# A change to a kernel

A Trainium2 kernel in raw Bass. Each change is traced through the code before it is run; then its result is given, and at the end why.

## The inputs

From the reference program:

~~~python
kernel_name = 'mk_decoder_preln_d1_seqx_r8_5bb291'
~~~

The reference program's inputs, by name, type and shape:

~~~text
x: float32 [8, 256, 128]
ctx_1024: float32 [8, 256, 128]
L0_attn_norm_w: float32 [128]
L0_attn_Wq: float32 [128, 1024]
L0_attn_Wkv: float32 [128, 2048]
L0_attn_Wout: float32 [1024, 128]
L0_attn_Wg: float32 [128, 16]
L0_ffn_Wg: float32 [128, 12]
L0_ffn_Wup: float32 [12, 128, 512]
L0_ffn_bup: float32 [12, 512]
L0_ffn_Wdown: float32 [12, 512, 128]
L0_ffn_bdown: float32 [12, 128]
~~~

## The kernel

This version passes the check below. Parts that the changes do not touch are left out, as marked.

~~~python
from contextlib import ExitStack
import numpy as np
import concourse.bass as bass
from concourse import mybir
F32 = mybir.dt.float32
F32R = mybir.dt.float32r
BF16 = mybir.dt.bfloat16
I32 = mybir.dt.int32
ALU = mybir.AluOpType
ACT = mybir.ActivationFunctionType
AX = mybir.AxisListType
P = 128
B, S, D = 8, 256, 128
T = S // P
NT = B * T
H, DH = 16, 64
PAIRS = H // 2
# ... lines 18 to 23 left out
N = B * S
# ... lines 25 to 32 left out
PAD = S + SLOTS
# ... lines 34 to 45 left out
def retention_tables():
    half = RD // 2
    base = (np.arange(0, RD, 2, dtype=np.float32) + np.float32(0.4 * RD)) / np.float32(1.4 * RD)
    pos = np.arange(S, dtype=np.float32)
    scale = base[None, :] ** (pos / np.float32(512.0))[:, None]
# ... lines 51 to 53 left out
    decay = gamma.astype(np.float64)[None, :] ** np.arange(S)[:, None]
    sign = np.tile([-1.0, 1.0], half)
    out = []
    for s, g in ((scale, decay), (1.0 / scale, 1.0 / decay)):
        for f, w in ((np.cos(angle), np.ones(RD)), (np.sin(angle), sign)):
            t = np.repeat(f.astype(np.float64) * s, 2, axis=1) * w
            out.append((g[:, :, None] * t[:, None, :]).reshape(S, RH * RD))
    return np.stack(out).reshape(4, T, P, D).transpose(2, 0, 1, 3).astype(np.float32).copy()
def bc(ap, dim, n):
    shape = list(ap.shape)
    return ap.unsqueeze(dim).broadcast_to(shape[:dim] + [n] + shape[dim:])
def decoder(nc, x, ctx, norm_w, wq, wkv, wout, wg, f_wg, f_wup, f_bup, f_wdown, f_bdown, tables, out):
    with ExitStack() as stack:
        def sb(name, shape, dt=F32):
            return stack.enter_context(nc.sbuf_tensor(name, shape, dt))
        def bank(name):
            return stack.enter_context(nc.psum_tensor(name, [P, 512], F32))
        def sem(name):
            return stack.enter_context(nc.semaphore(name))
        x_all = sb("x_all", [P, NT, D])
        wq_sb = sb("wq_sb", [P, H * DH])
        wkv_sb = sb("wkv_sb", [P, 2 * H * DH])
        wout_sb = sb("wout_sb", [P, PAIRS, D])
        wg_sb = sb("wg_sb", [P, H])
        fwg_sb = sb("fwg_sb", [P, E])
        normw_sb = sb("normw_sb", [P, 1])
        tab = sb("tab", [P, 4, T, D])
        bup_sb = sb("bup_sb", [P, E, HC])
        bup_rows = sb("bup_rows", [E * HC, P])
        w3_all = sb("w3_all", [P, NT, TOPK])
        wT = sb("wT", [P, 2, 2, P])
        a_sb = sb("a_sb", [P, H, P])
        a_hi = sb("a_hi", [P, H, P], F32R)
        a_lo = sb("a_lo", [P, H, P], F32R)
        wv_hi = sb("wv_hi", [P, H * DH], F32R)
# ... lines 89 to 94 stand in the diff
        ident16 = sb("ident16", [P, P], BF16)
        mask16 = sb("mask16", [P, 2, P], BF16)
        tri = sb("tri", [P, P])
        ones = sb("ones", [P, P])
        st6 = sb("st6", [P, NT, 6])
        mv = sb("mv", [P, NT, 2])
        rs1 = sb("rs1", [P, NT])
        r_ln = sb("r_ln", [P, NT])
        ms = sb("ms", [P, NT])
        nwt = sb("nwt", [P, NT])
# ... lines 105 to 111 stand in the diff
        v_sb = sb("v_sb", [P, T, H, VW])
        mx = sb("mx", [P, 2, 2, 2])
        nmx = sb("nmx", [P, 2, 2, 2])
        p_sb = sb("p_sb", [P, 2, 2, BLOCKS * P])
        pT = sb("pT", [P, 2, 2, BLOCKS * P])
        rr = sb("rr", [P, T, 2])
        rg = sb("rg", [P, T, 2])
        o_sb = sb("o_sb", [P, 2, T, P])
        oT = sb("oT", [P, PAIRS, T, P])
        x1b = sb("x1b", [P, T, D])
        x2b = sb("x2b", [P, T, D])
        bst = sb("bst", [P, T, 6])
        bmv = sb("bmv", [P, T, 2])
        brs = sb("brs", [P, T])
        brs3 = sb("brs3", [P, T])
        xn2 = sb("xn2", [P, T, D])
        xc3 = sb("xc3", [P, T, D])
        xn3 = sb("xn3", [P, T, D])
        xn3T = sb("xn3T", [P, S])
        ctx_b = sb("ctx_b", [P, T, D])
        kq1 = sb("kq1", [P, T, D])
        kq2 = sb("kq2", [P, T, D])
        kt = sb("kt", [P, T, D])
        qt = sb("qt", [P, T, D])
        kv = sb("kv", [P, T, 2, HALF])
        sum4 = sb("sum4", [P, HALF // RD, 4])
# ... lines 138 to 190 left out
        y3 = [a[:, 0:TOPK * FOUT * D].rearrange("p (k n d) -> p k n d", k=TOPK, n=FOUT) for a in (
            wkv_sb, a_sb[:, :, :].rearrange("p h d -> p (h d)"),
            p_sb[:, :, :, :].rearrange("p a h k -> p (a h k)"), pT[:, :, :, :].rearrange("p a h k -> p (a h k)"))]
        spare = sb("spare", [P, 1])
        spare_p = sb("spare_p", [P, 4])
        s1 = [bank("s1_even"), bank("s1_odd")]
        s0 = bank("s0")
        zb = bank("zb")
        tb = [bank("tb_a"), bank("tb_b")]
        ob = bank("ob")
        xb = bank("xb")
        pair_bank = [s1, [zb, ob]]
        ld_x, ld_w, ld_wo, ld_c, ld_ctx, stored = (
            sem(n) for n in ("ld_x", "ld_w", "ld_wo", "ld_c", "ld_ctx", "stored"))
        ld_e = [sem(f"ld_e{u}") for u in range(DEPTH)]
        ld_b = [sem(f"ld_b{u}") for u in range(DEPTH)]
        scattered = [sem(f"scattered{u}") for u in range(DEPTH)]
        dispatched, padded, ld_y = sem("dispatched"), sem("padded"), [sem(f"ld_y{c}") for c in range(NT // FOUT)]
        consts = sem("consts")
        consts_v = sem("consts_v")
        tables_ready = sem("tables_ready")
        pw_T, pw_A, aw_T, aw_A = sem("pw_T"), sem("pw_A"), sem("aw_T"), sem("aw_A")
        stat1 = sem("stat1")
        pe_S, pe_T, pe_PV, pe_OT, pe_Z, pe_XT, pe_G, pe_V, pe_OUT, pe_RET, pe_XN, pe_LG = (
            sem(n) for n in ("pe_S", "pe_T", "pe_PV", "pe_OT", "pe_Z", "pe_XT", "pe_G", "pe_V", "pe_OUT",
                             "pe_RET", "pe_XN", "pe_LG"))
# ... lines 217 to 224 stand in the diff
        f_T, f_xg, f_up, f_gelu, f_dn, f_y, f_out = (
            sem(n) for n in ("f_T", "f_xg", "f_up", "f_gelu", "f_dn", "f_y", "f_out"))
        xs = nc.dram_tensor("tokens_by_expert", (ROWS, ROW), F32, kind="Internal").ap()
        ys = nc.dram_tensor("results_by_token", (TOPK * N, D), F32, kind="Internal").ap()
        def at(b, per, k):
            if isinstance(b, tuple):
                return b[0] * per + (b[1] * per + k)
            return b * per + k
        def wait(eng, s, value):
            if not isinstance(value, int) or value > 0:
                eng.wait_ge(s, value)
        def back(b):
            return (b[0], b[1] - 1) if isinstance(b, tuple) else b - 1
        def after(b):
            return (b[0], b[1] + 1) if isinstance(b, tuple) else b + 1
        def tile_of(b, t):
            return (b[0] * T + (b[1] * T + t)) if isinstance(b, tuple) else b * T + t
        def lagged(cur, prev, s, lag):
            b = cur if s >= lag else prev
            if b is None:
                return None
            return b, (s - lag) % PAIRS
        block = stack.enter_context(nc.Block())
        @block.sync
        def _(sp):
            sp.dma_start(x_all[:, :, :], x.rearrange("b (t p) d -> p (b t) d", p=P)).then_inc(ld_x, 16)
            sp.dma_start(wq_sb[:, :], wq).then_inc(ld_w, 16)
            sp.dma_start(wkv_sb[:, :], wkv).then_inc(ld_w, 16)
            sp.dma_start(normw_sb[:, :], norm_w.rearrange("(p a) -> p a", a=1)).then_inc(ld_c, 16)
            sp.dma_start(tab[:, :, :, :], tables).then_inc(ld_c, 16)
            sp.dma_start(wg_sb[:, :], wg).then_inc(ld_c, 16)
# ... lines 256 to 269 left out
            def load(g):
                for u in range(DEPTH):
                    t = (g[0] * DEPTH + (g[1] * DEPTH + u)) if isinstance(g, tuple) else g * DEPTH + u
                    wait(sp, f_y, at(back(g), DEPTH, u + 1) if g != 0 else 0)
# ... lines 274 to 297 left out
        def _(pool):
            pool.memset(ident[:, :], 0.0).then_inc(p_chain, 1)
# ... lines 300 to 314 left out
            for m in (ident, ident16):
# ... lines 316 to 338 left out
            def outer(b):
                pool.wait_ge(ld_ctx, at(b, 16, 16))
                wait(pool, pe_RET, at(b, 4, 0))
# ... lines 342 to 366 left out
            def pack(b):
                pool.wait_ge(v_xn3, at(b, 1, 1))
                wait(pool, dispatched, at(b, 16 * T * TOPK, 16))
# ... lines 370 to 387 left out
                pool.tensor_copy(x_all[:, bass.ds(tile_of(b, 0), T), :], x2b[:, :, :]).then_inc(p_keep, 1)
            outer(0)
            with pool.Fori(0, B - 1) as i:
                queries((i, 0))
                retained((i, 0))
                keep((i, 0))
                pack((i, 0))
                outer((i, 1))
                dispatch((i, 0))
            queries(B - 1)
            retained(B - 1)
            keep(B - 1)
            pack(B - 1)
            dispatch(B - 1)
            def send(g):
                for u in range(DEPTH):
                    pool.wait_ge(p_cell, at(g, DEPTH, u + 1))
                    pool.wait_ge(f_y, at(g, DEPTH, u + 1))
                    carry(3).then_inc(p_cell, 1)
                    for a in range(HALVES):
                        pool.indirect_dma_start(
                            out=ys, out_offset=bass.IndirectOffsetOnAxis(ap=row_i[:, u, a:a + 1], axis=0),
                            in_=y_sb[:, u, a, :], in_offset=None,
                            bounds_check=TOPK * N - 1, oob_is_err=False).then_inc(scattered[u], 16)
            with pool.Fori(0, GROUPS) as i:
# ... lines 413 to 421 stand in the diff
                    ins = act.activation(a_hi[:, 2 * s + h, :], pair_bank[s % 2][h][:, 0:P], ACT.Copy)
                ins.then_inc(aw_A, 1)
            act.wait_ge(pw_A, PAIRS + 1)
            act.activation(bup_sb[:, :, :].rearrange("p e c -> p (e c)"), s0[:, 0:E * HC], ACT.Copy).then_inc(aw_A, 1)
            act.wait_ge(ld_w, 32)
            act.activation(wv_hi[:, :], wkv_sb[:, H * DH:], ACT.Copy).then_inc(a_hi_wv, 1)
# ... lines 428 to 435 stand in the diff
            def probs(b, s):
                act.wait_ge(v_nm, at(b, PAIRS, s + 1))
                w = s % 2
                for h in range(2):
                    act.activation(p_sb[:, w, h, 0:P], s0[:, h * P:(h + 1) * P], ACT.Exp,
                                   bias=nmx[:, w, 0, h:h + 1], scale=SCALE)
                    ins = act.activation(p_sb[:, w, h, P:3 * P], s1[w][:, h * S:(h + 1) * S], ACT.Exp,
                                         bias=nmx[:, w, 1, h:h + 1], scale=SCALE)
                ins.then_inc(a_P, 1)
            def pT_out(b, s):
                act.wait_ge(pe_T, at(b, PAIRS, s + 1))
                for h in range(2):
                    ins = act.activation(pT[:, s % 2, h, :], tb[h][:, 0:BLOCKS * P], ACT.Copy)
                ins.then_inc(a_PT, 1)
            def oT_out(b, s):
                act.wait_ge(pe_OT, at(b, PAIRS, s + 1))
                act.activation(oT[:, s, :, :].rearrange("p t i -> p (t i)"), zb[:, 0:S], ACT.Copy).then_inc(a_oT, 1)
            def v_out(b, n, src, t, half):
# ... lines 454 to 461 stand in the diff
                    pT_out(*w)
                if cur is not None:
# ... lines 464 to 487 stand in the diff
                for s in range(PAIRS):
                    step((i, 1), (i, 0), (i, 2), s)
            for s in range(PAIRS):
                step(B - 1, B - 2, None, s)
            for s in range(PAIRS):
                step(None, B - 1, None, s)
            def gelu(g, u):
                act.wait_ge(ld_b[u], at(g, 32, 32))
                for j in range(2):
                    act.wait_ge(f_up, at(g, 2 * DEPTH, 2 * u + j + 1))
                    for m in range(2):
                        n = 2 * j + m
                        ins = act.activation(hT[:, u % 2, n, :], (s1, tb)[u % 2][j][:, m * SLOTS:(m + 1) * SLOTS],
                                             ACT.Gelu, bias=bup_now[:, u, n:n + 1])
                    ins.then_inc(f_gelu, 1)
            def biases(g, u):
                t = (g[0] * DEPTH + (g[1] * DEPTH + u)) if isinstance(g, tuple) else g * DEPTH + u
                if g != 0:
                    act.wait_ge(f_y, at(back(g), DEPTH, u + 1))
                e = act.value_load(plan[0:1, 1, bass.ds(t, 1)], min_val=0, max_val=E - 1)
                act.dma_start(bup_now[:, u, :], bup_sb[:, bass.ds(e, 1), :].rearrange("p a c -> p (a c)")).then_inc(ld_b[u], 16)
                act.dma_start(bdn_now[:, u, :], f_bdown[bass.ds(e, 1), :].broadcast_to([P, D])).then_inc(ld_b[u], 16)
            def tiles(g, last):
                for u in range(DEPTH):
                    gelu(g, u)
                    if u + AHEAD < DEPTH:
                        biases(g, u + AHEAD)
                    elif not last:
                        biases(after(g), u + AHEAD - DEPTH)
            act.wait_ge(v_plan, 1)
            for u in range(AHEAD):
                biases(0, u)
            tiles(0, False)
            with act.Fori(0, GROUPS - 2) as i:
                tiles((i, 1), False)
            tiles(GROUPS - 1, True)
        @block.tensor
# ... lines 525 to 539 stand in the diff
                                    start=True, stop=True)
                ins.then_inc(pw_A, 1)
            pe.wait_ge(aw_A, PAIRS)
            pe.wait_ge(consts_v, 5)
            pe.wait_ge(ld_c, 48)
            pe.wait_ge(ld_wo, 48)
            pe.transpose(s0[:, 0:E * HC], bup_rows[:, :], ident[0:E * HC, 0:E * HC]).then_inc(pw_A, 1)
# ... lines 547 to 566 stand in the diff
                if s == 3:
# ... lines 568 to 577 stand in the diff
                s0v = s0[:, 0:S].rearrange("p (h j) -> p h j", h=2)
                split_product(s1v, (xT_hi[:, P:2 * P], xT_lo[:, P:2 * P]), (z_hi[:, :, :], z_lo[:, :, :]), False)
                pe.matmul(s1v[:, :, P:2 * P], ident16[:, :], mask16[:, :, :], start=False, stop=True, skip_group_check=True)
                wait(pe, a_P, at(b, PAIRS, s))
                split_product(s0v, (xT_hi[:, 0:P], xT_lo[:, 0:P]), (z_hi[:, :, 0:P], z_lo[:, :, 0:P]), False)
                pe.matmul(s0v, ident16[:, :], mask16[:, :, :], start=False, stop=True, skip_group_check=True).then_inc(pe_S, 1)
            def turn(b, s):
                pe.wait_ge(a_P, at(b, PAIRS, s + 1))
                wait(pe, a_PT, at(b, PAIRS, s))
                if s == 1:
                    pe.wait_ge(v_V, at(b, 2, 2))
                    pe.wait_ge(a_V, at(b, 2, 2))
                for h in range(2):
                    for k in range(BLOCKS):
                        ins = pe.transpose(tb[h][:, k * P:(k + 1) * P], p_sb[:, s % 2, h, k * P:(k + 1) * P], ident[:, :])
                ins.then_inc(pe_T, 1)
            def weigh(b, s):
                pe.wait_ge(a_PT, at(b, PAIRS, s + 1))
                wait(pe, v_norm, at(b, PAIRS, s))
                if s == 0:
                    pe.wait_ge(v_V, at(b, 2, 2))
                    pe.wait_ge(a_V, at(b, 2, 2))
                for h in range(2):
                    for qt_, blocks in ((0, (0,)), (1, (1, 2))):
                        for n, k in enumerate(blocks):
                            c = (qt_ * 2 + h) * VW
                            ins = pe.matmul(ob[:, c:c + VW], pT[:, s % 2, h, k * P:(k + 1) * P],
                                            v_sb[:, n, 2 * s + h, :], start=(n == 0), stop=(n == len(blocks) - 1))
                ins.then_inc(pe_PV, 1)
            def o_turn(b, s, z_out_of):
                pe.wait_ge(v_norm, at(b, PAIRS, s + 1))
                wait(pe, v_z, z_out_of)
                wait(pe, a_oT, at(b, PAIRS, s))
                for t in range(T):
                    ins = pe.transpose(zb[:, t * P:(t + 1) * P], o_sb[:, s % 2, t, :], ident[:, :])
                ins.then_inc(pe_OT, 1)
            def gates(b, prev):
# ... lines 615 to 621 stand in the diff
                if b == 0:
                    pe.wait_ge(v_split, 3)
                plan = ((xb, 0, 0), (zb, 1, 1), (tb[0], 0, 1), (tb[1], 1, 0))
                for n, (dst, t, half) in enumerate(plan):
                    if n == 1:
                        pe.wait_ge(v_z, at(b, PAIRS, 3))
                        if prev is not None:
                            pe.wait_ge(a_oT, at(prev, PAIRS, 7))
                    if n == 2:
                        pe.wait_ge(a_PT, at(b, PAIRS, 1))
                    c, k = slice(t * P, (t + 1) * P), slice(half * 512, half * 512 + 512)
                    split_product(dst[:, :], (xT_hi[:, c], xT_lo[:, c]), (wv_hi[:, k], wv_lo[:, k]), True).then_inc(pe_V, 1)
            def project(cur, b, pairs):
                if cur is not None:
                    pe.wait_ge(a_V, at(cur, 2, 1))
                pe.wait_ge(a_oT, at(b, PAIRS, pairs[-1] + 1))
                for t in range(T):
                    for s in pairs:
                        ins = pe.matmul(xb[:, t * P:(t + 1) * P], oT[:, s, t, :], wout_sb[:, s, :],
                                        start=(t == 0 and s == 0), stop=(s == PAIRS - 1), skip_group_check=True)
                return ins
            def state(b, t, half):
                n = 2 * t + half
                if n == 0:
                    pe.wait_ge(v_x1, at(b, 1, 1))
                    pe.wait_ge(p_kv, at(b, 1, 1))
                else:
                    pe.wait_ge(v_ret, at(b, 4, n))
                if t:
                    pe.matmul(xb[:, :], ones[:, :], kv[:, 0, half, :], start=True, stop=False)
                pe.matmul(xb[:, :], tri[:, :], kv[:, t, half, :], start=(t == 0), stop=True).then_inc(pe_RET, 1)
            def ffn_in(b):
                pe.wait_ge(v_xc3, at(b, 1, 1))
                pe.wait_ge(v_ret, at(b, 4, 4))
                for t in range(T):
                    ins = pe.transpose(xb[:, t * P:(t + 1) * P], xc3[:, t, :], ident[:, :])
                ins.then_inc(pe_XN, 1)
            def logits(b):
                pe.wait_ge(a_xn3T, at(b, 1, 1))
                for t in range(T):
                    ins = pe.matmul(xb[:, t * E:(t + 1) * E], xn3T[:, t * P:(t + 1) * P], fwg_sb[:, :], start=True, stop=True)
                ins.then_inc(pe_LG, 1)
            def counts(b):
                pe.wait_ge(v_hit, at(b, 1, 1))
                o = [xb[:, 64 + n * E:64 + (n + 1) * E] for n in range(3)]
                pe.matmul(o[0], tri16[:, :], hit16[:, 0, :], start=True, stop=True)
                pe.matmul(o[1], ones16[:, :], hit16[:, 0, :], start=True, stop=False)
                pe.matmul(o[1], tri16[:, :], hit16[:, 1, :], start=False, stop=True)
                pe.matmul(o[2], ones16[:, :], hit16[:, 0, :], start=True, stop=False)
                pe.matmul(o[2], ones16[:, :], hit16[:, 1, :], start=False, stop=True).then_inc(pe_CNT, 1)
# ... lines 672 to 679 stand in the diff
                    if s in (4, 5):
                        state(prev, s - 4, 0)
# ... lines 682 to 691 stand in the diff
                    logits(prev)
# ... lines 693 to 720 stand in the diff
                for s in range(PAIRS):
                    step((i, 1), (i, 0), (i, 2), s)
            for s in range(PAIRS):
                step(B - 1, B - 2, None, s)
            for s in range(PAIRS):
                step(None, B - 1, None, s)
            def turn_tokens(g, u):
                pe.wait_ge(ld_e[u], at(g, 16 * 3, 16 * 3))
                wait(pe, f_xg, at(g, DEPTH, u - 1))
                for a in range(HALVES):
                    ins = pe.transpose((xb, s0)[u % 2][:, a * P:(a + 1) * P], xg[:, u, a, 0:D], ident[:, :])
                ins.then_inc(f_T, 1)
            def up(g, u):
                pe.wait_ge(f_xg, at(g, DEPTH, u + 1))
                wait(pe, f_gelu, at(g, 2 * DEPTH, 2 * (u - 1)))
                for n in range(HC):
                    ins = pe.matmul((s1, tb)[u % 2][n // 2][:, (n % 2) * SLOTS:(n % 2 + 1) * SLOTS],
                                    wup_sb[:, u, n * P:(n + 1) * P], xgT[:, u % 2, :], start=True, stop=True)
                    if n % 2:
                        ins.then_inc(f_up, 1)
            def down(g, u):
                pe.wait_ge(f_gelu, at(g, 2 * DEPTH, 2 * (u + 1)))
                wait(pe, f_y, at(g, DEPTH, u - 1))
                for a in range(HALVES):
                    for n in range(HC):
                        ins = pe.matmul((zb, ob)[u % 2][:, a * D:(a + 1) * D], hT[:, u % 2, n, a * P:(a + 1) * P],
                                        wdn_sb[:, u, n, :], start=(n == 0), stop=(n == HC - 1))
                ins.then_inc(f_dn, 1)
            def tiles(g, first, last):
                for u in range(DEPTH):
                    if u < DEPTH - 1:
                        turn_tokens(g, u + 1)
                    elif not last:
# ... lines 754 to 757 left out
                    elif not first:
                        down(back(g), DEPTH - 1)
# ... lines 760 to 766 left out
        def _(dve):
# ... lines 768 to 796 left out
            link1(dve.tensor_tensor(ms[:, :], r_ln[:, :], r_ln[:, :], ALU.mult))
            link1(dve.tensor_tensor(rs1[:, :], ms[:, :], mv[:, :, 1], ALU.mult))
            link1(dve.tensor_scalar(ms[:, :], rs1[:, :], RMS_EPS, None, ALU.add))
            rsqrt(link1, ms[:, :], ms[:, :], NT)
            link1(dve.tensor_tensor(rs1[:, :], ms[:, :], r_ln[:, :], ALU.mult))
            CHAIN = 66
            sent = [0]
            def chain(i=None):
                def link(ins, carry=False):
                    sent[0] += 1
                    ins.then_inc(v_chain, 1)
                    dve.wait_ge(v_chain, sent[0] if i is None else i * CHAIN + sent[0])
                    if carry:
                        dve.memset(spare[:, :], 0.0)
                return link
            def norm_in(b):
                wait(dve, pe_XT, at(b, 1, 0))
                for t in range(T):
                    n = tile_of(b, t)
                    ins = dve.tensor_scalar(xrn[:, t, :], x_all[:, bass.ds(n, 1), :].rearrange("p a d -> p (a d)"),
                                            mv[:, bass.ds(n, 1), 0], rs1[:, bass.ds(n, 1)], ALU.subtract, ALU.mult)
                ins.then_inc(v_xrn, 1)
            def maxima(b, s, link):
                dve.wait_ge(pe_S, at(b, PAIRS, s + 1))
                w = s % 2
                dve.tensor_reduce(mx[:, w, 0, :], s0[:, 0:S].rearrange("p (h j) -> p h j", h=2), AX.X, ALU.max)
# ... lines 823 to 830 stand in the diff
                                  ALU.subtract).then_inc(v_z, 1)
            def normalise(b, s, link):
                if s == 0:
                    dve.wait_ge(a_ge, at(b, 1, 1))
                    link(dve.tensor_scalar(gate1[:, :, :], gexp[:, :, :], 1.0, None, ALU.add))
                    link(dve.reciprocal(gate[:, :, :], gate1[:, :, :]))
                dve.wait_ge(pe_PV, at(b, PAIRS, s + 1))
                o = ob[:, 0:4 * VW].rearrange("p (t h v) -> p t h v", t=T, h=2)
                link(dve.reciprocal(rr[:, :, :], o[:, :, :, DH]))
                link(dve.tensor_tensor(rg[:, :, :], rr[:, :, :], gate[:, :, 2 * s:2 * s + 2], ALU.mult))
                dve.tensor_tensor(o_sb[:, s % 2, :, :].rearrange("p t (h v) -> p t h v", h=2), o[:, :, :, 0:DH],
                                  bc(rg[:, :, :], 3, DH), ALU.mult).then_inc(v_norm, 1)
            def v_out(b, n, src, t, half):
                dve.wait_ge(pe_V, at(b, 4, n))
                dve.tensor_copy(v_sb[:, t, half * 8:half * 8 + 8, 0:DH], src[:, :].rearrange("p (h d) -> p h d", h=8)).then_inc(v_V, 1)
            def centre(link, src, dst):
                for t in range(T):
                    ins = dve.bn_stats(bst[:, t, :], src[:, t, :])
                link(ins, carry=True)
                for t in range(T):
                    ins = dve.bn_aggr(bmv[:, t, :], bst[:, t, :])
                link(ins)
                for t in range(T):
                    ins = dve.tensor_scalar(dst[:, t, :], src[:, t, :], bmv[:, t, 0:1], None, ALU.subtract)
                return ins
# ... lines 856 to 858 left out
            def first_residual(b, link):
                dve.wait_ge(pe_OUT, at(b, 1, 1))
                ins = dve.tensor_tensor(x1b[:, :, :], x_all[:, bass.ds(tile_of(b, 0), T), :],
                                        xb[:, 0:S].rearrange("p (t d) -> p t d", t=T), ALU.add)
# ... lines 863 to 865 left out
            def read_state(b, t, half):
                n = 2 * t + half
                dve.wait_ge(pe_RET, at(b, 4, n + 1))
                if n == 0:
                    dve.wait_ge(p_q, at(b, 1, 1))
                if n >= 2:
                    dve.wait_ge(p_ret, at(b, 4, n - 1))
                q = qt[:, t, half * 64:(half + 1) * 64].rearrange("p (h d) -> p h d", h=8)
                dve.tensor_tensor(prod[:, half, :].rearrange("p (h e d) -> p h e d", h=8, e=RD),
                                  xb[:, :].rearrange("p (h d e) -> p h e d", h=8, d=RD),
                                  bc(q, 2, RD), ALU.mult).then_inc(v_ret, 1)
# ... lines 877 to 887 left out
            def route_a(b, link):
                dve.wait_ge(pe_LG, at(b, 1, 1))
                dve.tensor_tensor(lg[:, :, 0:E], xb[:, 0:T * E].rearrange("p (t e) -> p t e", t=T),
# ... lines 891 to 896 left out
                dve.tensor_tensor(dl[:, :, :], lg[:, :, 0:E], bc(top[:, :, 0], 2, E), ALU.subtract).then_inc(v_dl, 1)
# ... lines 898 to 903 left out
            def route_b(b, link):
                dve.wait_ge(a_el, at(b, 1, 1))
                link(dve.tensor_tensor(hw[:, :, :], hit[:, :, :], el[:, :, :], ALU.mult))
                link(dve.tensor_reduce(es[:, :], hw[:, :, :], AX.X, ALU.add))
                link(dve.reciprocal(er[:, :], es[:, :]))
                dve.tensor_tensor(cwb[:, :, :], hw[:, :, :], bc(er[:, :], 2, E), ALU.mult)
                dve.wait_ge(pe_CNT, at(b, 1, 1))
                link(dve.tensor_tensor(place[:, :, :], xb[:, 64:64 + T * E].rearrange("p (t e) -> p t e", t=T),
                                       bc(filled[:, :], 1, T), ALU.add))
                dve.tensor_tensor(slot1[:, :, :], place[:, :, :], hit[:, :, :], ALU.mult)
                dve.tensor_tensor(filled[:, :], filled[:, :], xb[:, 64 + T * E:64 + 3 * E], ALU.add).then_inc(v_filled, 1)
            def route_c(b, link):
                dve.wait_ge(v_filled, at(b, 1, 2))
                dve.memset(spare[:, :], 0.0)
                for t in range(T):
                    ins = dve.max(last3[:, t, :], slot1[:, t, :])
                wait(dve, dispatched, at(b, 16 * T * TOPK, 16))
                link(ins)
                dve.tensor_scalar(slot_i[:, :, :], last3[:, :, 0:TOPK], -1.0, None, ALU.add)
                link(dve.tensor_tensor(same[:, :, :, :], bc(slot1[:, :, :], 2, TOPK), bc(last3[:, :, 0:TOPK], 3, E), ALU.is_equal))
                dve.tensor_copy(packed[:, :, :, D].bitcast(I32), result_row[:, :, :]).then_inc(v_slot, 1)
                link(dve.tensor_tensor(samew[:, :, :, :], same[:, :, :, :], bc(cwb[:, :, :], 2, TOPK), ALU.mult))
                dve.tensor_scalar(result_row[:, :, :], result_row[:, :, :], float(S), None, ALU.add)
                link(dve.tensor_reduce(w3_all[:, bass.ds(tile_of(b, 0), T), :], samew[:, :, :, :], AX.X, ALU.add))
            def step(cur, prev, nxt, older, s, link):
                if cur is not None:
# ... lines 930 to 944 stand in the diff
                        route_a(prev, link)
                if cur is not None and s + 1 == PAIRS and nxt is not None:
                    z_low(nxt, 0)
                if (cur is not None or prev is not None) and (w := lagged(cur, prev, s, 2)) and (cur is not None or s < 2):
                    normalise(*w, link)
                if cur is not None and s == 1:
                    v_out(cur, 2, zb, 1, 1)
                    v_out(cur, 3, tb[0], 0, 1)
# ... lines 953 to 960 stand in the diff
                    if s == 7:
                        scale_third()
                if older is not None and s == 1:
                    route_c(older, link)
            def batch(cur, prev, nxt, link):
                for s in range(2, PAIRS):
                    step(cur, prev, nxt, None, s, link)
                    if s == 2 and nxt is not None:
                        norm_in(nxt)
                for s in range(2):
                    step(nxt, cur, None, prev, s, link)
            norm_in(0)
            dve.wait_ge(aw_A, 1)
            dve.tensor_tensor(a_lo[:, 0:2, :], a_sb[:, 0:2, :], a_hi[:, 0:2, :], ALU.subtract).then_inc(v_split, 1)
            x_low(0)
            dve.wait_ge(aw_A, PAIRS)
            dve.tensor_tensor(a_lo[:, 2:H, :], a_sb[:, 2:H, :], a_hi[:, 2:H, :], ALU.subtract).then_inc(v_split, 1)
            z_low(0, 0)
            dve.wait_ge(a_hi_wv, 1)
            dve.tensor_tensor(wv_lo[:, :], wkv_sb[:, H * DH:], wv_hi[:, :], ALU.subtract).then_inc(v_split, 1)
            step(0, None, None, None, 0, chain())
            step(0, None, None, None, 1, chain())
            batch(0, None, 1, chain())
            with dve.Fori(0, B - 2) as i:
                before = sent[0]
# ... lines 986 to 997 left out
            linkp(dve.tensor_tensor(count[:, :], filled[:, :], region[:, :], ALU.subtract))
# ... lines 999 to 1008 left out
            linkp(dve.tensor_tensor(off[:, :], tau[:, :], begun[:, :], ALU.subtract))
# ... lines 1010 to 1012 left out
            def tokens(g, u):
                dve.wait_ge(f_T, at(g, DEPTH, u + 1))
                dve.tensor_copy(xgT[:, u % 2, :], (xb, s0)[u % 2][:, 0:SLOTS]).then_inc(f_xg, 1)
# ... lines 1016 to 1018 left out
            def results(g, u):
                dve.wait_ge(f_dn, at(g, DEPTH, u + 1))
                dve.tensor_tensor(y_sb[:, u, :, :], (zb, ob)[u % 2][:, 0:HALVES * D].rearrange("p (a d) -> p a d", a=HALVES),
                                  bc(bdn_now[:, u, :], 1, HALVES), ALU.add).then_inc(f_y, 1)
            def tiles(g, first, last):
                for u in range(DEPTH):
                    if u < DEPTH - 1:
                        tokens(g, u + 1)
                    elif not last:
# ... lines 1028 to 1030 left out
                    elif not first:
                        results(back(g), DEPTH - 1)
# ... lines 1033 to 1050 left out
def kernel(**inputs):
# ... lines 1052 to 1060 left out
    args.append(nc.dram_tensor("out_0", (B, S, D), F32, kind="ExternalOutput").ap())
# ... lines 1062 to 1064 left out
~~~

## The check

Each version is built for the chip and then run in the instruction-level simulator with its race detector on. The run must end, and the outputs must be finite and agree with the reference within bounds. A version can fail by a data race, a semaphore race, a deadlock, NaN or inf, wrong values, a read of memory that it has not written, or a refusal by the build. The simulator fills memory that was never written with NaN and refuses most reads of bytes that still belong to an earlier tile.

## Change 1, to the kernel above

~~~diff
--- before.py
+++ after.py
@@ -89,6 +89,9 @@
         wv_lo = sb("wv_lo", [P, H * DH], F32R)
         xT_hi = sb("xT_hi", [P, S], F32R)
         xT_lo = sb("xT_lo", [P, S], F32R)
+        xN = sb("xN", [P, S])
+        xN_hi = sb("xN_hi", [P, S], F32R)
+        xN_lo = sb("xN_lo", [P, S], F32R)
         z_hi = sb("z_hi", [P, 2, S], F32R)
         z_lo = sb("z_lo", [P, 2, S], F32R)
         ident = sb("ident", [P, P])
@@ -105,7 +108,6 @@
         nwa = sb("nwa", [P, NT])
         nwy = sb("nwy", [P, NT])
         xrn = sb("xrn", [P, T, D])
-        xT = sb("xT", [P, S])
         gexp = sb("gexp", [P, T, H])
         gate1 = sb("gate1", [P, T, H])
         gate = sb("gate", [P, T, H])
@@ -217,8 +219,8 @@
         v_nm, v_split, v_xlo, v_z, v_norm, v_V, v_x1, v_x2, v_xn2, v_ret, v_xc3, v_xn3, v_lg, v_dl, v_cw, v_xrn, v_chain = (
             sem(n) for n in ("v_nm", "v_split", "v_xlo", "v_z", "v_norm", "v_V", "v_x1", "v_x2", "v_xn2", "v_ret", "v_xc3", "v_xn3",
                              "v_lg", "v_dl", "v_cw", "v_xrn", "v_chain"))
-        a_P, a_z, a_hi_wv, a_PT, a_oT, a_V, a_xT, a_ge, a_xn3T, a_el = (
-            sem(n) for n in ("a_P", "a_z", "a_hi_wv", "a_PT", "a_oT", "a_V", "a_xT", "a_ge", "a_xn3T", "a_el"))
+        a_P, a_z, a_hi_wv, a_PT, a_oT, a_V, a_xT, a_xN, a_ge, a_xn3T, a_el = (
+            sem(n) for n in ("a_P", "a_z", "a_hi_wv", "a_PT", "a_oT", "a_V", "a_xT", "a_xN", "a_ge", "a_xn3T", "a_el"))
         p_kv, p_q, p_sum, p_ret, p_pack, p_keep, p_cell, p_chain = (
             sem(n) for n in ("p_kv", "p_q", "p_sum", "p_ret", "p_pack", "p_keep", "p_cell", "p_chain"))
         pe_CNT, v_hit, v_filled, v_slot, v_pad, v_plan, v_fin = (sem(n) for n in ("pe_CNT", "v_hit", "v_filled", "v_slot", "v_pad", "v_plan", "v_fin"))
@@ -413,9 +415,13 @@
                 send((i, 0))
         @block.scalar
         def _(act):
-            for s in range(PAIRS):
+            def wT_out(s):
                 act.wait_ge(pw_T, s + 1)
                 act.activation(wT[:, s % 2, :, :].rearrange("p a d -> p (a d)"), tb[s % 2][:, 0:2 * P], ACT.Copy).then_inc(aw_T, 1)
+            wT_out(0)
+            for s in range(PAIRS):
+                if s + 1 < PAIRS:
+                    wT_out(s + 1)
                 act.wait_ge(pw_A, s + 1)
                 for h in range(2):
                     act.activation(a_sb[:, 2 * s + h, :], pair_bank[s % 2][h][:, 0:P], ACT.Copy)
@@ -428,8 +434,14 @@
             act.wait_ge(ld_c, 48)
             def xT_out(b):
                 act.wait_ge(pe_XT, at(b, 1, 1))
-                act.activation(xT[:, :], zb[:, 0:S], ACT.Copy, scale=normw_sb[:, 0:1])
-                act.activation(xT_hi[:, :], zb[:, 0:S], ACT.Copy, scale=normw_sb[:, 0:1]).then_inc(a_xT, 1)
+                act.activation(xN[:, :], zb[:, S:2 * S], ACT.Copy, scale=normw_sb[:, 0:1])
+                act.activation(xN_hi[:, :], zb[:, S:2 * S], ACT.Copy, scale=normw_sb[:, 0:1]).then_inc(a_xN, 1)
+            def next_x(b):
+                act.wait_ge(v_xlo, at(b, 1, 1))
+                if b != 0:
+                    act.wait_ge(pe_S, at(back(b), PAIRS, PAIRS))
+                act.activation(xT_hi[:, :], xN_hi[:, :], ACT.Copy)
+                act.activation(xT_lo[:, :], xN_lo[:, :], ACT.Copy).then_inc(a_xT, 1)
             def z_out(b, s):
                 act.wait_ge(pe_Z, at(b, PAIRS, s + 1))
                 act.activation(z_hi[:, :, :].rearrange("p h j -> p (h j)"), zb[:, :], ACT.Copy).then_inc(a_z, 1)
@@ -454,8 +466,11 @@
                 act.wait_ge(pe_V, at(b, 4, n))
                 act.activation(v_sb[:, t, half * 8:half * 8 + 8, 0:DH], src[:, :].rearrange("p (h d) -> p h d", h=8), ACT.Copy).then_inc(a_V, 1)
             def step(cur, prev, nxt, s):
-                if cur is not None and nxt is not None and s == PAIRS - 1:
-                    xT_out(nxt)
+                if prev is not None and s == 7:
+                    act.wait_ge(pe_XN, at(prev, 1, 1))
+                    act.activation(xn3T[:, :], xb[:, 0:S], ACT.Copy).then_inc(a_xn3T, 1)
+                if cur is not None and nxt is not None and s == 7:
+                    next_x(nxt)
                 if cur is not None and s + 1 < PAIRS:
                     z_out(cur, s + 1)
                 if (w := lagged(cur, prev, s, 1)) and (cur is not None or s < 1):
@@ -464,24 +479,24 @@
                     if s + 1 == PAIRS and nxt is not None:
                         z_out(nxt, 0)
                     probs(cur, s)
+                    if s == 1:
+                        act.wait_ge(pe_G, at(cur, 1, 1))
+                        act.activation(gexp[:, :, :].rearrange("p t h -> p (t h)"), xb[:, 32:32 + T * H], ACT.Exp, scale=-1.0).then_inc(a_ge, 1)
                 if (w := lagged(cur, prev, s, 3)) and (cur is not None or s < 3):
                     oT_out(*w)
+                if s == 3 and nxt is not None:
+                    xT_out(nxt)
                 if cur is not None:
-                    if s == 0:
-                        act.wait_ge(pe_G, at(cur, 1, 1))
-                        act.activation(gexp[:, :, :].rearrange("p t h -> p (t h)"), xb[:, 32:32 + T * H], ACT.Exp, scale=-1.0).then_inc(a_ge, 1)
                     if s == 1:
                         v_out(cur, 1, xb, 0, 0)
                         v_out(cur, 4, tb[1], 1, 0)
                 if prev is not None:
-                    if s == 6:
-                        act.wait_ge(pe_XN, at(prev, 1, 1))
-                        act.activation(xn3T[:, :], xb[:, 0:S], ACT.Copy).then_inc(a_xn3T, 1)
                     if s == 7:
                         act.wait_ge(v_dl, at(prev, 1, 1))
                         act.activation(el[:, :, :], dl[:, :, :], ACT.Exp).then_inc(a_el, 1)
             xT_out(0)
             z_out(0, 0)
+            next_x(0)
             for s in range(PAIRS):
                 step(0, None, 1, s)
             with act.Fori(0, B - 2) as i:
@@ -525,15 +540,17 @@
         def _(pe):
             pe.wait_ge(consts, 5)
             pe.wait_ge(ld_w, 32)
-            for s in range(PAIRS):
-                if s >= 2:
-                    pe.wait_ge(aw_T, s - 1)
+            def weights_T(s):
+                wait(pe, aw_T, s - 1)
                 for q, w in ((0, wq_sb), (1, wkv_sb)):
                     ins = pe.transpose(tb[s % 2][:, q * P:(q + 1) * P], w[:, s * P:(s + 1) * P], ident[:, :])
                 ins.then_inc(pw_T, 1)
+            weights_T(0)
+            for s in range(PAIRS):
+                if s + 1 < PAIRS:
+                    weights_T(s + 1)
                 pe.wait_ge(aw_T, s + 1)
-                if s >= 2:
-                    pe.wait_ge(aw_A, s - 1)
+                wait(pe, aw_A, s - 1)
                 for h in range(2):
                     r = slice(h * DH, (h + 1) * DH)
                     ins = pe.matmul(pair_bank[s % 2][h][:, 0:P], wT[r, s % 2, 1, :], wT[r, s % 2, 0, :],
@@ -547,20 +564,21 @@
             pe.wait_ge(aw_A, PAIRS + 1)
             def x_T(b):
                 pe.wait_ge(v_xrn, at(b, 1, 1))
-                if b != 0:
-                    pe.wait_ge(v_z, at(back(b), PAIRS, PAIRS))
-                    pe.wait_ge(a_oT, at(back(b), PAIRS, PAIRS - 4))
-                for t in range(T):
-                    ins = pe.transpose(zb[:, t * P:(t + 1) * P], xrn[:, t, :], ident[:, :])
+                for t in range(T):
+                    ins = pe.transpose(zb[:, S + t * P:S + (t + 1) * P], xrn[:, t, :], ident[:, :])
                 ins.then_inc(pe_XT, 1)
             def split_product(o, lhs, rhs, last):
                 for n, (l, m) in enumerate(((0, 0), (0, 1), (1, 0))):
                     ins = pe.matmul(o, lhs[l], rhs[m], start=(n == 0), stop=(last and n == 2), skip_group_check=True)
                 return ins
-            def z_of(b, s, turned):
+            def z_of(b, s, turned, nxt):
                 wait(pe, a_oT, turned)
                 if s == 0:
                     pe.wait_ge(v_xlo, at(b, 1, 1))
+                if s == 1:
+                    pe.wait_ge(a_xT, at(b, 1, 1))
+                if nxt is not None and s == 5:
+                    pe.wait_ge(a_xN, at(nxt, 1, 1))
                 if b == 0 and s < 2:
                     pe.wait_ge(v_split, s + 1)
                 wait(pe, v_z, at(b, PAIRS, s))
@@ -568,10 +586,12 @@
                     pe.wait_ge(v_V, at(b, 2, 1))
                 for h in range(2):
                     ins = split_product(zb[:, h * S:(h + 1) * S], (a_hi[:, 2 * s + h, :], a_lo[:, 2 * s + h, :]),
-                                        (xT_hi[:, :], xT_lo[:, :]), True)
+                                        (xT_hi[:, :], xT_lo[:, :]) if s else (xN_hi[:, :], xN_lo[:, :]), True)
                 ins.then_inc(pe_Z, 1)
             def scores(b, s):
                 pe.wait_ge(v_z, at(b, PAIRS, s + 1))
+                if s == 0:
+                    pe.wait_ge(a_xT, at(b, 1, 1))
                 wait(pe, a_P, at(b, PAIRS, s - 1))
                 w = s % 2
                 s1v = s1[w][:, :].rearrange("p (h j) -> p h j", h=2)
@@ -615,7 +635,7 @@
                 if prev is not None:
                     pe.wait_ge(v_filled, at(prev, 1, 1))
                 for t in range(T):
-                    ins = pe.matmul(xb[:, 32 + t * H:32 + (t + 1) * H], xT[:, t * P:(t + 1) * P], wg_sb[:, :], start=True, stop=True)
+                    ins = pe.matmul(xb[:, 32 + t * H:32 + (t + 1) * H], xN[:, t * P:(t + 1) * P], wg_sb[:, :], start=True, stop=True)
                 ins.then_inc(pe_G, 1)
             def values(b, prev):
                 pe.wait_ge(a_ge, at(b, 1, 1))
@@ -672,8 +692,6 @@
             def step(cur, prev, nxt, s):
                 if cur is not None:
                     scores(cur, s)
-                    if s == PAIRS - 1 and nxt is not None:
-                        x_T(nxt)
                 if prev is not None:
                     if s == 3:
                         project(cur, prev, [PAIRS - 1]).then_inc(pe_OUT, 1)
@@ -682,10 +700,14 @@
                 done = at(prev, PAIRS, PAIRS + s - 3) if s < 4 and prev is not None else at(cur, PAIRS, s - 3) if cur is not None else 0
                 z_seen = 0 if prev is None else at(prev, PAIRS, PAIRS)
                 if cur is not None and s + 1 < PAIRS:
-                    z_of(cur, s + 1, done)
+                    z_of(cur, s + 1, done, nxt)
                     z_seen = at(cur, PAIRS, s + 2)
+                if cur is not None and s == 1:
+                    gates(cur, prev)
                 if (w := lagged(cur, prev, s, 1)) and (cur is not None or s < 1):
                     turn(*w)
+                if prev is not None and s == 7:
+                    ffn_in(prev)
                 if prev is not None and s == 2:
                     project(cur, prev, list(range(PAIRS - 1)))
                 if prev is not None and s == 7:
@@ -693,28 +715,24 @@
                 if cur is not None and s + 1 == PAIRS:
                     z_seen = at(cur, PAIRS, PAIRS)
                     if nxt is not None:
-                        z_of(nxt, 0, done)
+                        z_of(nxt, 0, done, None)
                         z_seen = at(nxt, PAIRS, 1)
-                if prev is not None and s == 5:
-                    state(prev, 1, 1)
                 if (w := lagged(cur, prev, s, 2)) and (cur is not None or s < 2):
                     weigh(*w)
                 if (w := lagged(cur, prev, s, 3)) and (cur is not None or s < 3):
                     o_turn(*w, z_seen)
+                if s == 3 and nxt is not None:
+                    x_T(nxt)
                 if cur is not None:
-                    if s == 0:
-                        gates(cur, prev)
                     if s == 1:
                         values(cur, prev)
                 if prev is not None:
-                    if s == 4:
-                        state(prev, 0, 1)
-                    if s == 6:
-                        ffn_in(prev)
+                    if s in (4, 5):
+                        state(prev, s - 4, 1)
                     if s == 7:
                         counts(prev)
             x_T(0)
-            z_of(0, 0, 0)
+            z_of(0, 0, 0, None)
             for s in range(PAIRS):
                 step(0, None, 1, s)
             with pe.Fori(0, B - 2) as i:
@@ -823,8 +841,8 @@
                 link(dve.tensor_reduce(mx[:, w, 1, :], s1[w][:, :].rearrange("p (h j) -> p h j", h=2), AX.X, ALU.max))
                 dve.tensor_scalar(nmx[:, w, :, :], mx[:, w, :, :], -SCALE, None, ALU.mult).then_inc(v_nm, 1)
             def x_low(b):
-                dve.wait_ge(a_xT, at(b, 1, 1))
-                dve.tensor_tensor(xT_lo[:, :], xT[:, :], xT_hi[:, :], ALU.subtract).then_inc(v_xlo, 1)
+                dve.wait_ge(a_xN, at(b, 1, 1))
+                dve.tensor_tensor(xN_lo[:, :], xN[:, :], xN_hi[:, :], ALU.subtract).then_inc(v_xlo, 1)
             def z_low(b, s):
                 dve.wait_ge(a_z, at(b, PAIRS, s + 1))
                 dve.tensor_tensor(z_lo[:, :, :].rearrange("p h j -> p (h j)"), zb[:, :], z_hi[:, :, :].rearrange("p h j -> p (h j)"),
@@ -930,15 +948,13 @@
                     maxima(cur, s, link)
                     if s + 1 < PAIRS:
                         z_low(cur, s + 1)
-                    elif nxt is not None:
+                    if s == 4 and nxt is not None:
                         x_low(nxt)
                 if older is not None and s == 0:
                     route_b(older, link)
                 if prev is not None:
                     if s in (4, 5):
                         read_state(prev, s - 4, 0)
-                    if s == 5:
-                        read_state(prev, 1, 1)
                     if s == 6:
                         second_residual(prev, link)
                     if s == 7:
@@ -953,8 +969,9 @@
                 if prev is not None:
                     if s == 3:
                         first_residual(prev, link)
+                    if s in (4, 5):
+                        read_state(prev, s - 4, 1)
                     if s == 4:
-                        read_state(prev, 0, 1)
                         deviation(link, brs)
                     if s == 6:
                         deviation(link, brs3)
~~~

### Trace

1. Hunks, in order.
- Allocations: `xT` goes; `xN`, `xN_hi`, `xN_lo` ([P, S]) come, a net growth of 2 KiB per partition. Semaphore `a_xN` is added.
- ACT prologue: `wT_out(s + 1)` runs ahead. PE prologue: `weights_T(s + 1)` likewise (`tb`, `wT`, `pw_T`, `aw_T`, `aw_A`).
- ACT `xT_out` reads `zb[:, S:2 * S]` into `xN`, `xN_hi`; `next_x` copies into `xT_hi`, `xT_lo` and increments `a_xT`.
- ACT step: the `xn3T` copy goes to the front of step 7, `next_x(nxt)` follows it, `gexp` moves to step 1, `xT_out(nxt)` moves to step 3 after `oT_out`.
- PE `x_T` loses its `v_z` and `a_oT` waits, writes `zb[:, S:]`, and moves to the end of step 3. `z_of` gains waits and reads `xN_*` for s = 0. `scores` waits `a_xT`. `gates` reads `xN` and moves to step 1; `ffn_in` to step 7; `state` (1,1) later.
- DVE: `x_low` works on `xN` at step 4; `read_state(prev, 1, 1)` moves later.

2. Space. Growth is 2 KiB; the total rests on omitted allocations and cannot be formed.

3. Prologue. Does the run-ahead overwrite `tb` or `wT` early? `weights_T(s+1)` waits `aw_T` ≥ s. At s = 0 there is no wait and `tb[1]` is fresh; at s = 3, `tb[0]` waits `aw_T` ≥ 3, so `wT_out(2)` has read it; s = 7 sends nothing further. ACT writes `wT[:, (s+1) % 2]` after `pw_T` ≥ s+2. The matmuls of s-1, which read that slot, precede `weights_T(s+1)` on PE, and the Trainium skill states that matmuls complete in program order. The pair banks wait `aw_A` ≥ s-1, the evacuation of s-2. There is no cycle: `weights_T(s+1)` needs only `wT_out(s-1)`.

4. First batch. `x_T(0)` writes upper `zb` after `pe.wait_ge(aw_A, PAIRS + 1)`. ACT `xT_out(0)` gives `a_xN` 1, DVE `x_low(0)` gives `v_xlo` 1, and `z_of(0, 0)` waits for that. ACT then runs `z_out(0,0)` and `next_x(0)`; `scores(0,0)` waits `a_xT` ≥ 1. Every reader of `xN_lo` and `xT_lo` has its writer first. `a_xN` also covers `xN`, since `xN` and `xN_hi` are written in order on ACT's FIFO and the second write carries the increment.

5. Reuse of `xN`. `xT_out(nxt)` at step 3 overwrites what `z_of(cur,0)` and `gates(cur)` (step 1) read. It waits `pe_XT` of nxt, incremented by transposes behind both on PE. `x_low(nxt)` overwrites `xN_lo` after `a_xN`. Its earlier reader `next_x(cur)` incremented `a_xT`, which PE waited for before that `pe_XT`. These are ordered.

6. Reuse of `xT_hi`. `next_x(nxt)` waits `pe_S` at 8 of cur. `scores(cur,7)` is the last reader, and `z_of(cur,7)` lies ahead of it on PE. This closes for tuples too: for b = (i,2), `back` gives (i,1).

7. Step 7 for a cycle. ACT begins with `pe_XN` of prev. PE runs `scores(cur,7)`, `turn(cur,6)`, `ffn_in(prev)`, needing `a_P` 7 (ACT step 6), `v_xc3` and `v_ret` 4. `logits` then needs `a_xn3T`, given at ACT's front. `z_of(nxt,0)` needs `a_oT` 4 of cur (ACT step 6) and `v_xlo` (DVE step 4). `z_out(nxt,0)` and `probs(cur,7)` follow. There is no circle.

8. Step 1. ACT runs `pT_out(0)`, `probs(1)`, `gexp`, then the value copies; PE runs `gates`, `turn(0)`, then `values`, which waits `a_ge`. `turn` does not wait on `gexp`. DVE needs `a_ge` first in `normalise(cur,0)` at its step 2. This runs forward.

9. States. PE sends n = 0, 1 in step 4 and n = 2, 3 in step 5, each waiting `v_ret` ≥ n. DVE reads in the same order, n = 3 after `p_ret` ≥ 2. `ffn_in` at step 7 waits `v_ret` 4. This holds.

10. `x_T` in step 3, with its waits removed. PE order there, cur = 0, nxt = 1: `z_of(0,4)`, `turn(0,2)`, `weigh(0,1)`, `o_turn(0,0,z_seen)` with z_seen = 5, then `x_T(1)`. Are the readers of z 4 gone? `o_turn` waits `v_z` ≥ 5, which DVE's `z_low(0,4)` gives after `a_z`. Upper `zb` is therefore free of z readers.

11. Is the lower half free as well? `o_turn(0,0)` transposes into `zb[:, 0:S]` and increments `pe_OT` to 1. ACT then runs `oT_out(0,0)`, `zb[:, 0:S]` being its source. On PE the next instructions are `pe.wait_ge(v_xrn, at(b, 1, 1))`, value 2, and the transposes into `zb[:, S + t * P:...]`. `zb` is one [P, 512] fp32 bank, so the ACT read and the PE writes share a bank in all four quadrants.

12. Does `v_xrn` ≥ 2 imply that `oT_out(0,0)` has finished? DVE increments it in `norm_in(1)`, after its step 2, whose waits reach `pe_S` 3, `a_z` 4 and `pe_PV` 1, all before `pe_OT` 1 is consumed. It does not. The first PE wait that names this copy is in `z_of(0,5)` at step 4, `a_oT` ≥ 1, after `x_T`. The removed `a_oT` wait had no replacement.

13. Do disjoint columns excuse it? The Trainium skill's PSUM page states that a TensorE write and a ScalarE read on one bank and quadrant collide even at disjoint columns, and that the hardware does not arbitrate. The surrounding code orders whole banks: `gates` writes `xb[:, 32:64]` yet waits `v_filled`, which covers a DVE read from column 64 on.

14. Other batches: the same pair meets for (i,1) with nxt (i,2). The last batch has nxt None and sends no `x_T`. The following ACT read, `xT_out`, is ordered against `z_of(cur,5)` by `a_xN`.

15. Weighing. Buffers, counts and waits elsewhere close. The one open pair is `x_T(nxt)` on PE against `oT_out(cur,0)` on ACT in `zb`, first met in step 3 of batch 0. Bytes do not overlap, so values would survive a byte-exact view; the bank is unordered. Whether the two coincide in time depends on how late ACT reaches `oT_out` behind `probs`, but no semaphore separates them. Forecast: the race detector reports a PSUM bank conflict.

Verdict before the run: it fails with a data race (chance of passing: 27 in 100).

### Result

The version failed with a data race.

~~~text
PsumBankConflict: PSUM bank conflict (core 0): Activation READ(zb) and the earlier PE WRITE(zb) both use PSUM bank 3, partitions 0-31, and nothing orders them: the earlier instruction is PE instruction #145 and engine Activation is only synchronized with PE instructions through #143.
Prior Instruction I-2144 :  PE Matmult out=[dt.float32@zb_set+384:[[512, 128], [1, 128]]] in=[dt.float32@ident_set:[[128, 128], [1, 128]], dt.float32@xrn_set+128:[[256, 128], [1, 128]]] start_tensor_calc=True stop_tensor_calc=True is_transpose=True tile_size=(128, 128) tile_position=(0, 0)  update:S[pe_XT]++1
Current Instruction I-997 : ACT Activation wait:S[pe_OT]>=1 out=[dt.float32@oT_set:[[2048, 128], [1, 256]]] in=[dt.float32@zb_set:[[512, 128], [1, 256]], 0, 1, 0] func=ActivationFunctionType.Copy  update:S[a_oT]++1
~~~

## Trying a fix

Steps 11 and 12 found this: PE #145 is `x_T`'s second transpose, into `zb` column 384 (S + P), and I-997 is `oT_out(0, 0)`, which has only `pe_OT` ≥ 1. `x_T(nxt)` must wait for the current batch's first `a_oT` increment before touching `zb`.

~~~diff
--- before.py
+++ after.py
@@ -565,4 +565,6 @@
             def x_T(b):
                 pe.wait_ge(v_xrn, at(b, 1, 1))
+                if b != 0:
+                    pe.wait_ge(a_oT, at(back(b), PAIRS, 1))
                 for t in range(T):
                     ins = pe.transpose(zb[:, S + t * P:S + (t + 1) * P], xrn[:, t, :], ident[:, :])
~~~

The wait puts both transposes behind `oT_out(cur, 0)`; `back(b)` names the current batch for integers and tuples alike. ACT reaches that copy using only PE work already issued before `x_T`, so no circle forms, and the next `a_oT` increment needs `o_turn(cur, 1)`, behind the wait. `z_of(cur, 5)` still waits for `a_xN`. The remaining risk is a second fault in the moved `xb` work or in left-out lines; a pass is likely. Chance of passing: 87 in 100.

The patched version passed the check.

The pass confirms that the added `a_oT` wait orders `x_T(nxt)` behind `oT_out(cur, 0)`, which cures the fault; the patched version was not run on a chip. It gives up the overlap of those transposes with the copy, and holds PE work behind `x_T` too. "must wait" in the cause is too strong: issuing `x_T` before the `o_turn` transposes that raise `pe_OT` would also order the pair.

## Why change 1 failed

The deciding rule stands on the Trainium skill's PSUM page: two engines on one bank and quadrant have to be ordered, disjoint columns included. On a chip, accesses that overlap in time can raise `PSUM_COLLISION` and give wrong data. Before the change, `x_T` ran in step 7 behind `pe.wait_ge(a_oT, at(back(b), PAIRS, PAIRS - 4))`, which covered every `oT_out` whose `o_turn` PE had then issued for that batch.

The trace in hindsight. The forecast was right, with the right pair. Steps 11 and 12 decided it, and the result bears out step 13.

Step 9 is false in "each waiting `v_ret` ≥ n": for n = 0, `state` waits `v_x1` and `p_kv`, and `v_ret` is waited on only for n = 1, 2 and 3. The order it concludes still holds.

Step 7 relied on the `v_xc3` increment, which stands in left-out lines; step 2 left the space total open. The patched version passed the check with both of those parts unchanged.

To carry over. When a PSUM write moves or loses a wait, check every other engine's access to the same bank and quadrants, whatever the columns, including the reader released by the semaphore raised just before the moved write.
